# A change to a kernel

A Trainium2 kernel in Tile. Each change is traced through the code before it is run; then its result is given, and at the end why.

## The inputs

From the reference program:

~~~python
kernel_name = 'mk_xattn_ffn_d1_seqx_r4_a1f975'
~~~

The reference program's inputs, by name, type and shape:

~~~text
x: float32 [4, 512, 512]
ctx_1024: float32 [4, 512, 256]
L0_xattn_Wq: float32 [512, 512]
L0_xattn_bq: float32 [512]
L0_xattn_Wk: float32 [256, 512]
L0_xattn_bk: float32 [512]
L0_xattn_Wv: float32 [256, 512]
L0_xattn_bv: float32 [512]
L0_xattn_Wkv_dca: float32 [256, 1024]
L0_xattn_bkv_dca: float32 [1024]
L0_xattn_qn_w: float32 [32]
L0_xattn_qn_b: float32 [32]
L0_xattn_kn_w: float32 [32]
L0_xattn_kn_b: float32 [32]
L0_xattn_kn_dca_w: float32 [32]
L0_xattn_kn_dca_b: float32 [32]
L0_xattn_Wo: float32 [512, 512]
L0_xattn_bo: float32 [512]
L0_ffn_gate_w: float32 [64, 512]
L0_ffn_w_gate: float32 [64, 352, 512]
L0_ffn_w_up: float32 [64, 352, 512]
L0_ffn_w_down: float32 [64, 512, 352]
L0_ffn_sh_gate: float32 [704, 512]
L0_ffn_sh_up: float32 [704, 512]
L0_ffn_sh_down: float32 [512, 704]
~~~

## The kernel

This version passes the check below.

~~~python
from contextlib import ExitStack
import concourse.bass as bass
import concourse.tile as tile
from concourse import mybir
from concourse.masks import make_identity, make_upper_triangular
from concourse._compat import with_exitstack
F32 = mybir.dt.float32
I32 = mybir.dt.int32
U32 = mybir.dt.uint32
AF = mybir.ActivationFunctionType
ALU = mybir.AluOpType
AX = mybir.AxisListType
P = 128
B, S, D = 4, 512, 512
SC, KD = 512, 256
DCA = 16
SM = SC - DCA
H, HD = 16, 32
NT = B * S // P
TB = S // P
NC = D // P
E, F, TOPK = 64, 352, 6
CAP = 2 * ((B * S * TOPK + E - 1) // E)
CT = CAP // P
NCOL = E * CT
NSLOT = P * NCOL
FS = 704
FC = [(0, 128), (128, 128), (256, 96)]
FSC = [(i * P, min(P, FS - i * P)) for i in range((FS + P - 1) // P)]
SCALE = HD ** -0.5
LN_EPS, QK_EPS = 1e-5, 1e-6
FAR = float(1 << 20)
@with_exitstack
def xattn_moe_kernel(ctx, tc, a, out):
    nc = tc.nc
    const = ctx.enter_context(tc.tile_pool(name="const", bufs=1))
    keep = ctx.enter_context(tc.tile_pool(name="keep", bufs=1))
    dram = ctx.enter_context(tc.tile_pool(name="dram", bufs=1, space=bass.MemoryType.DRAM))
    h2_d = dram.tile([B * S, D], F32, name="h2_d")
    list_d = dram.tile([NSLOT, 1], I32, name="list_d")
    eo_d = dram.tile([NSLOT, D], F32, name="eo_d")
    acc = keep.tile([P, NT, D], F32, name="acc")
    for t in range(TB):
        nc.sync.dma_start(acc[:, t, :], a["x"][t * P:(t + 1) * P, :])
    ident = const.tile([P, P], F32, name="ident")
    make_identity(nc, ident)
    before = const.tile([P, P], F32, name="before")
    make_upper_triangular(nc, before, val=1.0, diag=False)
    ones = const.tile([P, P], F32, name="ones")
    nc.gpsimd.memset(ones, 1.0)
    mhalf = const.tile([P, H], F32, name="mhalf")
    nc.gpsimd.memset(mhalf, -0.5)
    expert_id = const.tile([P, E], F32, name="expert_id")
    nc.gpsimd.iota(expert_id, pattern=[[1, E]], base=0, channel_multiplier=0,
                   allow_small_or_imprecise_dtypes=True)
    slot0 = const.tile([P, E], F32, name="slot0")
    nc.gpsimd.iota(slot0, pattern=[[CT, E]], base=0, channel_multiplier=0,
                   allow_small_or_imprecise_dtypes=True)
    token_id = const.tile([P, NT], I32, name="token_id")
    nc.gpsimd.iota(token_id, pattern=[[P, NT]], base=0, channel_multiplier=1)
    zero_i = const.tile([P, NCOL], I32, name="zero_i")
    nc.gpsimd.memset(zero_i, 0)
    nc.gpsimd.dma_start(list_d.rearrange("(p c) o -> p (c o)", p=P), zero_i)
    slots = keep.tile([P, NT, TOPK], F32, name="slots")
    slot_put = keep.tile([P, NT, TOPK], I32, name="slot_put")
    slot_get = keep.tile([P, NT, TOPK], I32, name="slot_get")
    top_w = keep.tile([P, NT, TOPK], F32, name="top_w")
    taken = keep.tile([P, E], F32, name="taken")
    nc.gpsimd.memset(taken, 0.0)
    def rstd_of(pool, var, n, eps, tag):
        ve = pool.tile([P, n], F32, tag=tag + "_ve", name=tag + "_ve")
        nc.vector.tensor_scalar(ve, var, eps, None, ALU.add)
        r = pool.tile([P, n], F32, tag=tag + "_r", name=tag + "_r")
        nc.gpsimd.tensor_tensor(r, ve, mhalf[:, :n], ALU.pow)
        return r
    def layernorm(pool, dst, src, tag):
        st = pool.tile([P, 6], F32, tag=tag + "_st", name=tag + "_st")
        nc.vector.bn_stats(st, src)
        mv = pool.tile([P, 2], F32, tag=tag + "_mv", name=tag + "_mv")
        nc.vector.bn_aggr(mv, st)
        r = rstd_of(pool, mv[:, 1:2], 1, LN_EPS, tag)
        nc.vector.tensor_scalar(dst, src, mv[:, 0:1], r, ALU.subtract, ALU.mult)
    with ExitStack() as att:
        wts = att.enter_context(tc.tile_pool(name="wts", bufs=1))
        kvp = att.enter_context(tc.tile_pool(name="kvp", bufs=2))
        w2 = att.enter_context(tc.tile_pool(name="w2", bufs=2))
        small = att.enter_context(tc.tile_pool(name="small", bufs=4))
        ps_s = att.enter_context(tc.tile_pool(name="ps_s", bufs=2, space=bass.MemoryType.PSUM))
        ps_t = att.enter_context(tc.tile_pool(name="ps_t", bufs=2, space=bass.MemoryType.PSUM))
        ps_m = att.enter_context(tc.tile_pool(name="ps_m", bufs=2, space=bass.MemoryType.PSUM))
        wq = wts.tile([P, NC, D], F32, name="wq")
        wkv = wts.tile([P, KD // P, 2 * D], F32, name="wkv")
        wdca = wts.tile([P, KD // P, 2 * D], F32, name="wdca")
        wo = wts.tile([P, NC, D], F32, name="wo")
        gate = wts.tile([P, NC, E], F32, name="gate")
        bq = wts.tile([P, D], F32, name="bq")
        bo = wts.tile([P, D], F32, name="bo")
        bkv = wts.tile([P, 2 * D], F32, name="bkv")
        btail = wts.tile([P, 2 * D], F32, name="btail")
        lnp = wts.tile([P, 6, HD], F32, name="lnp")
        nc.sync.dma_start(wkv, a["wkv"].rearrange("(c p) n -> p c n", p=P))
        nc.sync.dma_start(bkv, a["bkv"].partition_broadcast(P))
        nc.scalar.dma_start(wdca, a["wdca"].rearrange("(c p) n -> p c n", p=P))
        tail = SM % P
        nc.scalar.dma_start(btail[:tail, :], a["bkv"].partition_broadcast(tail))
        nc.scalar.dma_start(btail[tail:, :], a["bdca"].partition_broadcast(P - tail))
        for i, n in enumerate(("qn_w", "qn_b", "kn_w", "kn_b")):
            nc.scalar.dma_start(lnp[:, i, :], a[n].partition_broadcast(P))
        for i, (n, m) in enumerate((("kn_w", "kn_dca_w"), ("kn_b", "kn_dca_b"))):
            nc.scalar.dma_start(lnp[:tail, 4 + i, :], a[n].partition_broadcast(tail))
            nc.scalar.dma_start(lnp[tail:, 4 + i, :], a[m].partition_broadcast(P - tail))
        nc.sync.dma_start(wq, a["wq"].rearrange("(c p) n -> p c n", p=P))
        nc.sync.dma_start(bq, a["bq"].partition_broadcast(P))
        nc.sync.dma_start(wo, a["wo"].rearrange("(c p) n -> p c n", p=P))
        nc.sync.dma_start(bo, a["bo"].partition_broadcast(P))
        nc.sync.dma_start(gate, a["gate_wT"].rearrange("(c p) n -> p c n", p=P))
        lnq = wts.tile([P, 2, HD], F32, name="lnq")
        nc.vector.tensor_scalar(lnq, lnp[:, 0:2, :], SCALE, None, ALU.mult)
        def transposed(dst, src, n):
            tp = ps_t.tile([P, n, P], F32, tag="tp", name="tp")
            for c in range(n):
                nc.tensor.transpose(tp[:, c, :], src[:, c * P:(c + 1) * P], ident)
            nc.scalar.copy(dst, tp)
        def head_norm(dst, src, w, b):
            def heads(v):
                return v.unsqueeze(2).to_broadcast([P, H, HD])
            def lanes(v):
                return v.unsqueeze(1).to_broadcast([P, H, HD])
            mean = small.tile([P, H], F32, tag="hn_mean", name="hn_mean")
            nc.vector.tensor_reduce(mean, src, AX.X, ALU.add)
            nc.vector.tensor_scalar(mean, mean, 1.0 / HD, None, ALU.mult)
            cen = w2.tile([P, H, HD], F32, tag="hn_cen", name="hn_cen")
            nc.vector.tensor_tensor(cen, src, heads(mean), ALU.subtract)
            sq = w2.tile([P, H, HD], F32, tag="hn_sq", name="hn_sq")
            nc.gpsimd.tensor_tensor(sq, cen, cen, ALU.mult)
            var = small.tile([P, H], F32, tag="hn_var", name="hn_var")
            nc.vector.tensor_reduce(var, sq, AX.X, ALU.add)
            nc.vector.tensor_scalar(var, var, 1.0 / HD, None, ALU.mult)
            r = rstd_of(small, var, H, QK_EPS, "hn")
            nc.vector.tensor_tensor(sq, cen, heads(r), ALU.mult)
            nc.gpsimd.tensor_tensor(cen, sq, lanes(w), ALU.mult)
            nc.gpsimd.tensor_tensor(dst, cen, lanes(b), ALU.add)
        def context_tile(b, i, kT, kv):
            y = w2.tile([P, KD], F32, tag="y", name="y")
            nc.sync.dma_start(y, a["ctx"][b * SC + i * P:b * SC + (i + 1) * P, :])
            last = i == SC // P - 1
            yT = w2.tile([P, KD // P, P], F32, tag="yT", name="yT")
            transposed(yT, y, KD // P)
            parts = [(yT, wkv)]
            if last:
                yD = w2.tile([P, KD // P, P], F32, tag="yD", name="yD", bufs=1)
                nc.gpsimd.memset(yD, 0.0)
                nc.gpsimd.tensor_copy(yD[:, :, tail:], yT[:, :, tail:])
                yM = w2.tile([P, KD // P, P], F32, tag="yM", name="yM", bufs=1)
                nc.gpsimd.memset(yM, 0.0)
                nc.gpsimd.tensor_copy(yM[:, :, :tail], yT[:, :, :tail])
                parts = [(yM, wkv), (yD, wdca)]
            for n in range(2):
                pk = ps_m.tile([P, D], F32, tag="mm", name="pk")
                steps = [(l[:, c, :], r[:, c, n * D:(n + 1) * D]) for l, r in parts for c in range(KD // P)]
                for s, (l, r) in enumerate(steps):
                    nc.tensor.matmul(pk, l, r, start=s == 0, stop=s == len(steps) - 1)
                nc.vector.tensor_tensor(kv[:, i, n * D:(n + 1) * D], pk,
                                        (btail if last else bkv)[:, n * D:(n + 1) * D], ALU.add)
            kn = w2.tile([P, D], F32, tag="kn", name="kn")
            k = kv[:, i, :].rearrange("p (h t d) -> p h t d", h=H, t=2)[:, :, 0, :]
            j = 4 if last else 2
            head_norm(kn.rearrange("p (h d) -> p h d", h=H), k, lnp[:, j, :], lnp[:, j + 1, :])
            transposed(kT[:, :, i * P:(i + 1) * P], kn, NC)
        def query_tile(t):
            xn = w2.tile([P, D], F32, tag="xn", name="xn")
            layernorm(small, xn, acc[:, t, :], "ln1")
            nc.gpsimd.tensor_tensor(acc[:, t, :], acc[:, t, :], bo, ALU.add)
            xnT = w2.tile([P, NC, P], F32, tag="T", name="xnT", bufs=3)
            transposed(xnT, xn, NC)
            pq = ps_m.tile([P, D], F32, tag="mm", name="pq")
            for c in range(NC):
                nc.tensor.matmul(pq, xnT[:, c, :], wq[:, c, :], start=c == 0, stop=c == NC - 1)
            q = w2.tile([P, D], F32, tag="q", name="q")
            nc.vector.tensor_tensor(q, pq, bq, ALU.add)
            qn = w2.tile([P, D], F32, tag="qn", name="qn")
            head_norm(qn.rearrange("p (h d) -> p h d", h=H), q.rearrange("p (h d) -> p h d", h=H),
                      lnq[:, 0, :], lnq[:, 1, :])
            qT = w2.tile([P, NC, P], F32, tag="qT", name="qT")
            transposed(qT, qn, NC)
            return qT
        def attend(t, qT, kT, kv):
            pc = ps_m.tile([P, D], F32, tag="mm", name="pc")
            sums = small.tile([P, H], F32, tag="sums", name="sums")
            for h0 in range(0, H, 2):
                ps = ps_s.tile([P, 2, SC], F32, tag="ps", name="ps")
                for i in range(2):
                    r0 = HD * ((h0 + i) % 4)
                    c = (h0 + i) // 4
                    nc.tensor.matmul(ps[:, i, :], qT[r0:r0 + HD, c, :], kT[r0:r0 + HD, c, :],
                                     start=True, stop=True)
                nm = small.tile([P, 2], F32, tag="nm", name="nm")
                nc.vector.tensor_reduce(nm, ps[:, :, :SM], AX.X, ALU.max, negate=True)
                nd = small.tile([P, 2], F32, tag="nd", name="nd")
                nc.vector.tensor_reduce(nd, ps[:, :, SM:], AX.X, ALU.max, negate=True)
                pr = w2.tile([P, 2, SC], F32, tag="pr", name="pr")
                for i in range(2):
                    nc.scalar.activation(pr[:, i, :SM], ps[:, i, :SM], AF.Exp, bias=nm[:, i:i + 1],
                                         accum_out=sums[:, h0 + i:h0 + i + 1])
                sh = small.tile([P, 2, DCA], F32, tag="sh", name="sh")
                nc.vector.tensor_tensor(sh, ps[:, :, SM:], nd.unsqueeze(2).to_broadcast([P, 2, DCA]), ALU.add)
                ed = small.tile([P, 2, DCA], F32, tag="ed", name="ed")
                nc.scalar.activation(ed, sh, AF.Exp)
                sd = small.tile([P, 2], F32, tag="sd", name="sd")
                nc.vector.tensor_reduce(sd, ed, AX.X, ALU.add)
                rd = small.tile([P, 2], F32, tag="rd", name="rd")
                nc.vector.reciprocal(rd, sd)
                fd = small.tile([P, 2], F32, tag="fd", name="fd")
                nc.vector.tensor_tensor(fd, rd, sums[:, h0:h0 + 2], ALU.mult)
                nc.vector.tensor_tensor(pr[:, :, SM:], ed, fd.unsqueeze(2).to_broadcast([P, 2, DCA]), ALU.mult)
                for i in range(2):
                    h = h0 + i
                    tp = ps_t.tile([P, SC // P, P], F32, tag="tp", name="tp")
                    for c in range(SC // P):
                        nc.tensor.transpose(tp[:, c, :], pr[:, i, c * P:(c + 1) * P], ident)
                    pT = w2.tile([P, SC // P, P], F32, tag="pT", name="pT")
                    if i:
                        nc.scalar.copy(pT, tp)
                    else:
                        nc.vector.tensor_copy(pT, tp)
                    for c in range(SC // P):
                        v0 = h * 2 * HD + HD
                        nc.tensor.matmul(pc[:, h * HD:(h + 1) * HD], pT[:, c, :], kv[:, c, v0:v0 + HD],
                                         start=c == 0, stop=c == SC // P - 1)
            rs = small.tile([P, H], F32, tag="rs", name="rs")
            nc.vector.reciprocal(rs, sums)
            cx = w2.tile([P, H, HD], F32, tag="cx", name="cx")
            nc.vector.tensor_tensor(cx, pc.rearrange("p (h d) -> p h d", h=H),
                                    rs.unsqueeze(2).to_broadcast([P, H, HD]), ALU.mult)
            cT = w2.tile([P, NC, P], F32, tag="T", name="cT", bufs=3)
            transposed(cT, cx.rearrange("p h d -> p (h d)"), NC)
            po = ps_m.tile([P, D], F32, tag="mm", name="po")
            for c in range(NC):
                nc.tensor.matmul(po, cT[:, c, :], wo[:, c, :], start=c == 0, stop=c == NC - 1)
            nc.vector.tensor_tensor(acc[:, t, :], po, acc[:, t, :], ALU.add)
        def route(t):
            h2 = w2.tile([P, D], F32, tag="h2", name="h2")
            layernorm(small, h2, acc[:, t, :], "ln2")
            nc.sync.dma_start(h2_d[t * P:(t + 1) * P, :], h2)
            hT = w2.tile([P, NC, P], F32, tag="T", name="hT", bufs=3)
            transposed(hT, h2, NC)
            pl = ps_m.tile([P, D], F32, tag="mm", name="pl")
            for c in range(NC):
                nc.tensor.matmul(pl[:, :E], hT[:, c, :], gate[:, c, :],
                                 start=c == 0, stop=c == NC - 1)
            nm = small.tile([P, 1], F32, tag="r_nm", name="r_nm")
            nc.vector.tensor_reduce(nm, pl[:, :E], AX.X, ALU.max, negate=True)
            ex = small.tile([P, E], F32, tag="r_ex", name="r_ex")
            se = small.tile([P, 1], F32, tag="r_se", name="r_se")
            nc.scalar.activation(ex, pl[:, :E], AF.Exp, bias=nm, accum_out=se)
            re = small.tile([P, 1], F32, tag="r_re", name="r_re")
            nc.vector.reciprocal(re, se)
            nc.vector.tensor_scalar(ex, ex, re, None, ALU.mult)
            top = small.tile([P, 8], F32, tag="r_top", name="r_top")
            nc.vector.max(top, ex)
            ti = small.tile([P, 8], U32, tag="r_ti", name="r_ti")
            nc.vector.max_index(ti, top, ex)
            tf = small.tile([P, 8], F32, tag="r_tf", name="r_tf")
            nc.vector.tensor_copy(tf, ti)
            ws = small.tile([P, 1], F32, tag="r_ws", name="r_ws")
            nc.vector.tensor_reduce(ws, top[:, :TOPK], AX.X, ALU.add)
            nc.vector.tensor_scalar(ws, ws, 1e-20, None, ALU.add)
            rw = small.tile([P, 1], F32, tag="r_rw", name="r_rw")
            nc.vector.reciprocal(rw, ws)
            hot = w2.tile([P, TOPK, E], F32, tag="r_hot", name="r_hot")
            nc.vector.tensor_tensor(hot, expert_id.unsqueeze(1).to_broadcast([P, TOPK, E]),
                                    tf[:, :TOPK].unsqueeze(2).to_broadcast([P, TOPK, E]), ALU.is_equal)
            goes = small.tile([P, E], F32, tag="r_goes", name="r_goes")
            nc.vector.tensor_reduce(goes, hot.rearrange("p k e -> p e k"), AX.X, ALU.add)
            pp = ps_m.tile([P, D], F32, tag="mm", name="pp")
            nc.tensor.matmul(pp[:, :E], before, goes, start=True, stop=False)
            nc.tensor.matmul(pp[:, :E], ones, taken, start=False, stop=True)
            nc.vector.tensor_tensor(taken, taken, goes, ALU.add)
            sl = small.tile([P, E], F32, tag="r_sl", name="r_sl")
            nc.vector.scalar_tensor_tensor(sl, pp[:, :E], float(NCOL), slot0, ALU.mult, ALU.add)
            for c in range(1, CT + 1):
                st = small.tile([P, E], F32, tag="r_st", name="r_st")
                nc.vector.tensor_scalar(st, pp[:, :E], float(c * P), FAR if c == CT else float(1 - P * NCOL),
                                        ALU.is_ge, ALU.mult)
                nc.vector.tensor_tensor(sl, sl, st, ALU.add)
            nc.vector.tensor_tensor(hot, hot, sl.unsqueeze(1).to_broadcast([P, TOPK, E]), ALU.mult)
            nc.vector.tensor_reduce(slots[:, t, :], hot, AX.X, ALU.add)
            nc.vector.tensor_copy(slot_put[:, t, :], slots[:, t, :])
            nc.vector.tensor_scalar(slot_get[:, t, :], slots[:, t, :], float(NSLOT - 1), None, ALU.min)
            has = small.tile([P, TOPK], F32, tag="r_has", name="r_has")
            nc.vector.tensor_scalar(has, slots[:, t, :], float(NSLOT), rw, ALU.is_lt, ALU.mult)
            nc.vector.tensor_tensor(top_w[:, t, :], top[:, :TOPK], has, ALU.mult)
            for k in range(TOPK):
                nc.gpsimd.indirect_dma_start(
                    out=list_d[:, :],
                    out_offset=bass.IndirectOffsetOnAxis(ap=slot_put[:, t, k:k + 1], axis=0),
                    in_=token_id[:, t:t + 1], in_offset=None,
                    bounds_check=NSLOT - 1, oob_is_err=False)
        kvs = {}
        def new_context(b):
            kvs[b] = (kvp.tile([P, NC, SC], F32, tag="kT", name="kT"),
                      kvp.tile([P, SC // P, 2 * D], F32, tag="kv", name="kv"))
        new_context(0)
        for i in range(SC // P):
            context_tile(0, i, *kvs[0])
        for b in range(B):
            if b + 1 < B:
                new_context(b + 1)
                for t in range((b + 1) * TB, (b + 2) * TB):
                    nc.sync.dma_start(acc[:, t, :], a["x"][t * P:(t + 1) * P, :])
            for i in range(TB):
                t = b * TB + i
                qT = query_tile(t)
                attend(t, qT, *kvs[b])
                route(t)
                if b + 1 < B:
                    context_tile(b + 1, i, *kvs[b + 1])
    swp = ctx.enter_context(tc.tile_pool(name="swp", bufs=1))
    ewp = ctx.enter_context(tc.tile_pool(name="ewp", bufs=2))
    m2 = ctx.enter_context(tc.tile_pool(name="m2", bufs=2))
    cgp = ctx.enter_context(tc.tile_pool(name="cgp", bufs=6))
    ps_x = ctx.enter_context(tc.tile_pool(name="ps_x", bufs=2, space=bass.MemoryType.PSUM))
    ps_g = ctx.enter_context(tc.tile_pool(name="ps_g", bufs=2, space=bass.MemoryType.PSUM))
    ps_d = ctx.enter_context(tc.tile_pool(name="ps_d", bufs=2, space=bass.MemoryType.PSUM))
    sgT = swp.tile([P, NC, FS], F32, name="sgT")
    suT = swp.tile([P, NC, FS], F32, name="suT")
    sdT = swp.tile([P, len(FSC), D], F32, name="sdT")
    nc.sync.dma_start(sgT, a["sh_gateT"].rearrange("(c p) n -> p c n", p=P))
    nc.sync.dma_start(suT, a["sh_upT"].rearrange("(c p) n -> p c n", p=P))
    nfull = FS // P
    nc.sync.dma_start(sdT[:, :nfull, :], a["sh_downT"][:nfull * P, :].rearrange("(c p) n -> p c n", p=P))
    nc.sync.dma_start(sdT[:FS - nfull * P, nfull, :], a["sh_downT"][nfull * P:, :])
    lists = swp.tile([P, NCOL], I32, name="lists")
    nc.gpsimd.dma_start(lists, list_d.rearrange("(p c) o -> p (c o)", p=P))
    def swiglu(hid, fc, f0, fn, wg, wu, xT, n):
        pg = ps_g.tile([P, 512], F32, tag="pg", name="pg")
        pu = ps_g.tile([P, 512], F32, tag="pu", name="pu")
        for dst, w in ((pg, wg), (pu, wu)):
            for c in range(NC):
                nc.tensor.matmul(dst[:fn, :n], w[:, c, f0:f0 + fn], xT[:, c, :],
                                 start=c == 0, stop=c == NC - 1)
        sg = m2.tile([P, 512], F32, tag="sg", name="sg")
        nc.scalar.activation(sg[:fn, :n], pg[:fn, :n], AF.Silu)
        nc.vector.tensor_tensor(hid[:fn, fc, :n], sg[:fn, :n], pu[:fn, :n], ALU.mult)
    def down(hid, chunks, wd, m):
        pd = ps_d.tile([P, D], F32, tag="pd", name="pd")
        for fc, (f0, fn) in enumerate(chunks):
            nc.tensor.matmul(pd, hid[:fn, fc, m * P:(m + 1) * P], wd[:fn, fc, :],
                             start=fc == 0, stop=fc == len(chunks) - 1)
        return pd
    def shared(b):
        hin = m2.tile([P, TB, D], F32, tag="hin", name="hin", bufs=1)
        nc.sync.dma_start(hin, h2_d[b * S:(b + 1) * S, :].rearrange("(m p) n -> p m n", p=P))
        xT = m2.tile([P, NC, S], F32, tag="sxT", name="sxT", bufs=1)
        for d in range(NC):
            tp = ps_x.tile([P, 512], F32, tag="tx", name="tx")
            for m in range(TB):
                nc.tensor.transpose(tp[:, m * P:(m + 1) * P], hin[:, m, d * P:(d + 1) * P], ident)
            nc.vector.tensor_copy(xT[:, d, :], tp)
        hid = m2.tile([P, len(FSC), 512], F32, tag="hid", name="hid", bufs=1)
        for fc, (f0, fn) in enumerate(FSC):
            swiglu(hid, fc, f0, fn, sgT, suT, xT, S)
        for m in range(TB):
            pd = down(hid, FSC, sdT, m)
            t = b * TB + m
            nc.vector.tensor_tensor(acc[:, t, :], pd, acc[:, t, :], ALU.add)
    def fetch(e):
        wg = ewp.tile([P, NC, F], F32, tag="wg", name="wg")
        nc.sync.dma_start(wg, a["w_gate"][e])
        wu = ewp.tile([P, NC, F], F32, tag="wu", name="wu")
        nc.sync.dma_start(wu, a["w_up"][e])
        wd = ewp.tile([P, len(FC), D], F32, tag="wd", name="wd")
        nf = F // P
        nc.sync.dma_start(wd[:, :nf, :], a["w_down"][e, :nf * P, :].rearrange("(c p) n -> p c n", p=P))
        nc.sync.dma_start(wd[:F - nf * P, nf, :], a["w_down"][e, nf * P:, :])
        xg = []
        for c in range(CT):
            x = m2.tile([P, D], F32, tag=f"xg{c}", name=f"xg{c}")
            nc.gpsimd.indirect_dma_start(
                out=x[:, :], out_offset=None, in_=h2_d[:, :],
                in_offset=bass.IndirectOffsetOnAxis(ap=lists[:, e * CT + c:e * CT + c + 1], axis=0))
            xg.append(x)
        return wg, wu, wd, xg
    def expert(e, wg, wu, wd, xg):
        xT = m2.tile([P, NC, CAP], F32, tag="xT", name="xT")
        for d in range(NC):
            tp = ps_x.tile([P, 512], F32, tag="tx", name="tx")
            for c in range(CT):
                nc.tensor.transpose(tp[:, c * P:(c + 1) * P], xg[c][:, d * P:(d + 1) * P], ident)
            nc.vector.tensor_copy(xT[:, d, :], tp[:, :CAP])
        hid = m2.tile([P, len(FC), CAP], F32, tag="ehid", name="ehid")
        for fc, (f0, fn) in enumerate(FC):
            swiglu(hid, fc, f0, fn, wg, wu, xT, CAP)
        eo = m2.tile([P, CT, D], F32, tag="eo", name="eo")
        for m in range(CT):
            pd = down(hid, FC, wd, m)
            nc.scalar.copy(eo[:, m, :], pd)
        nc.sync.dma_start(eo_d.rearrange("(p c) n -> p c n", p=P)[:, e * CT:(e + 1) * CT, :], eo)
    held = fetch(0)
    shared(0)
    shared(1)
    for e in range(E):
        ready = held
        if e + 1 < E:
            held = fetch(e + 1)
        expert(e, *ready)
    for b in range(B):
        if b >= 2:
            shared(b)
    for t in range(NT):
        for k in range(TOPK):
            g = cgp.tile([P, D], F32, tag="g", name="g")
            nc.gpsimd.indirect_dma_start(
                out=g[:, :], out_offset=None, in_=eo_d[:, :],
                in_offset=bass.IndirectOffsetOnAxis(ap=slot_get[:, t, k:k + 1], axis=0))
            nc.vector.scalar_tensor_tensor(acc[:, t, :], g, top_w[:, t, k:k + 1], acc[:, t, :],
                                           ALU.mult, ALU.add)
        nc.sync.dma_start(out[t * P:(t + 1) * P, :], acc[:, t, :])
def kernel(**inputs):
    import numpy as np
    import concourse.bacc as bacc
    from concourse.bass_utils import run_bass_kernel_spmd
    i = {n: np.asarray(v) for n, v in inputs.items()}
    x_, f_ = "L0_xattn_", "L0_ffn_"
    def head_major(w):
        s = w.shape[:-1]
        return np.swapaxes(w.reshape(s + (2, H, HD)), -3, -2).reshape(s + (2 * D,))
    def experts(w):
        return w.reshape(E, F, NC, P).transpose(0, 3, 2, 1)
    host = {
        "x": i["x"].reshape(B * S, D),
        "ctx": i["ctx_1024"].reshape(B * SC, KD),
        "wq": i[x_ + "Wq"], "bq": i[x_ + "bq"],
        "wkv": np.concatenate([i[x_ + "Wk"], i[x_ + "Wv"]], axis=1),
        "bkv": np.concatenate([i[x_ + "bk"], i[x_ + "bv"]]),
        "wdca": head_major(i[x_ + "Wkv_dca"]), "bdca": head_major(i[x_ + "bkv_dca"]),
        "wo": i[x_ + "Wo"], "bo": i[x_ + "bo"],
        "gate_wT": i[f_ + "gate_w"].T,
        "w_gate": experts(i[f_ + "w_gate"]), "w_up": experts(i[f_ + "w_up"]),
        "w_down": i[f_ + "w_down"].transpose(0, 2, 1),
        "sh_gateT": i[f_ + "sh_gate"].T, "sh_upT": i[f_ + "sh_up"].T, "sh_downT": i[f_ + "sh_down"].T,
    }
    for n in ("qn_w", "qn_b", "kn_w", "kn_b", "kn_dca_w", "kn_dca_b"):
        host[n] = i[x_ + n]
    nc = bacc.Bacc("TRN2", target_bir_lowering=False, num_devices=1)
    arrays, aps = {}, {}
    for n, v in host.items():
        v = np.ascontiguousarray(v)
        arrays[f"in_{n}"] = v
        aps[n] = nc.dram_tensor(f"in_{n}", v.shape, mybir.dt.from_np(v.dtype), kind="ExternalInput").ap()
    out = nc.dram_tensor("out", (B * S, D), F32, kind="ExternalOutput").ap()
    with tile.TileContext(nc) as tc:
        xattn_moe_kernel(tc, aps, out)
    r = run_bass_kernel_spmd(nc, [arrays], core_ids=[0])
    return r.results[0]["out"].reshape(B, S, D)
~~~

## The check

Each version is built for the chip and then run in the instruction-level simulator with its race detector on. The run must end, and the outputs must be finite and agree with the reference within bounds. A version can fail by a data race, a semaphore race, a deadlock, NaN or inf, wrong values, a read of memory that it has not written, or a refusal by the build. The simulator fills memory that was never written with NaN and refuses most reads of bytes that still belong to an earlier tile. Tile gives a tile its slot at its first write; tiles of one tag take their slots in the order in which the code first writes them, while other ready work may be reordered; a deadlock over slots is found when the kernel is built.

## Change 1, to the kernel above

~~~diff
--- before.py
+++ after.py
@@ -29,6 +29,7 @@
 FSC = [(i * P, min(P, FS - i * P)) for i in range((FS + P - 1) // P)]
 SCALE = HD ** -0.5
 LN_EPS, QK_EPS = 1e-5, 1e-6
+BEFORE = 2
 FAR = float(1 << 20)
 @with_exitstack
 def xattn_moe_kernel(ctx, tc, a, out):
@@ -61,8 +62,6 @@
     zero_i = const.tile([P, NCOL], I32, name="zero_i")
     nc.gpsimd.memset(zero_i, 0)
     nc.gpsimd.dma_start(list_d.rearrange("(p c) o -> p (c o)", p=P), zero_i)
-    slots = keep.tile([P, NT, TOPK], F32, name="slots")
-    slot_put = keep.tile([P, NT, TOPK], I32, name="slot_put")
     slot_get = keep.tile([P, NT, TOPK], I32, name="slot_get")
     top_w = keep.tile([P, NT, TOPK], F32, name="top_w")
     taken = keep.tile([P, E], F32, name="taken")
@@ -87,7 +86,8 @@
         small = att.enter_context(tc.tile_pool(name="small", bufs=4))
         ps_s = att.enter_context(tc.tile_pool(name="ps_s", bufs=2, space=bass.MemoryType.PSUM))
         ps_t = att.enter_context(tc.tile_pool(name="ps_t", bufs=2, space=bass.MemoryType.PSUM))
-        ps_m = att.enter_context(tc.tile_pool(name="ps_m", bufs=2, space=bass.MemoryType.PSUM))
+        ps_c = att.enter_context(tc.tile_pool(name="ps_c", bufs=1, space=bass.MemoryType.PSUM))
+        ps_m = att.enter_context(tc.tile_pool(name="ps_m", bufs=1, space=bass.MemoryType.PSUM))
         wq = wts.tile([P, NC, D], F32, name="wq")
         wkv = wts.tile([P, KD // P, 2 * D], F32, name="wkv")
         wdca = wts.tile([P, KD // P, 2 * D], F32, name="wdca")
@@ -133,16 +133,20 @@
             nc.vector.tensor_tensor(cen, src, heads(mean), ALU.subtract)
             sq = w2.tile([P, H, HD], F32, tag="hn_sq", name="hn_sq")
             nc.gpsimd.tensor_tensor(sq, cen, cen, ALU.mult)
+            yield
             var = small.tile([P, H], F32, tag="hn_var", name="hn_var")
             nc.vector.tensor_reduce(var, sq, AX.X, ALU.add)
             nc.vector.tensor_scalar(var, var, 1.0 / HD, None, ALU.mult)
             r = rstd_of(small, var, H, QK_EPS, "hn")
+            yield
             nc.vector.tensor_tensor(sq, cen, heads(r), ALU.mult)
             nc.gpsimd.tensor_tensor(cen, sq, lanes(w), ALU.mult)
             nc.gpsimd.tensor_tensor(dst, cen, lanes(b), ALU.add)
+            yield
         def context_tile(b, i, kT, kv):
             y = w2.tile([P, KD], F32, tag="y", name="y")
             nc.sync.dma_start(y, a["ctx"][b * SC + i * P:b * SC + (i + 1) * P, :])
+            yield
             last = i == SC // P - 1
             yT = w2.tile([P, KD // P, P], F32, tag="yT", name="yT")
             transposed(yT, y, KD // P)
@@ -155,6 +159,7 @@
                 nc.gpsimd.memset(yM, 0.0)
                 nc.gpsimd.tensor_copy(yM[:, :, :tail], yT[:, :, :tail])
                 parts = [(yM, wkv), (yD, wdca)]
+            yield
             for n in range(2):
                 pk = ps_m.tile([P, D], F32, tag="mm", name="pk")
                 steps = [(l[:, c, :], r[:, c, n * D:(n + 1) * D]) for l, r in parts for c in range(KD // P)]
@@ -162,97 +167,98 @@
                     nc.tensor.matmul(pk, l, r, start=s == 0, stop=s == len(steps) - 1)
                 nc.vector.tensor_tensor(kv[:, i, n * D:(n + 1) * D], pk,
                                         (btail if last else bkv)[:, n * D:(n + 1) * D], ALU.add)
+                yield
             kn = w2.tile([P, D], F32, tag="kn", name="kn")
             k = kv[:, i, :].rearrange("p (h t d) -> p h t d", h=H, t=2)[:, :, 0, :]
             j = 4 if last else 2
-            head_norm(kn.rearrange("p (h d) -> p h d", h=H), k, lnp[:, j, :], lnp[:, j + 1, :])
+            yield from head_norm(kn.rearrange("p (h d) -> p h d", h=H), k, lnp[:, j, :], lnp[:, j + 1, :])
             transposed(kT[:, :, i * P:(i + 1) * P], kn, NC)
-        def query_tile(t):
+        def query_tile(t, qT):
             xn = w2.tile([P, D], F32, tag="xn", name="xn")
             layernorm(small, xn, acc[:, t, :], "ln1")
             nc.gpsimd.tensor_tensor(acc[:, t, :], acc[:, t, :], bo, ALU.add)
+            yield
             xnT = w2.tile([P, NC, P], F32, tag="T", name="xnT", bufs=3)
             transposed(xnT, xn, NC)
+            yield
             pq = ps_m.tile([P, D], F32, tag="mm", name="pq")
             for c in range(NC):
                 nc.tensor.matmul(pq, xnT[:, c, :], wq[:, c, :], start=c == 0, stop=c == NC - 1)
             q = w2.tile([P, D], F32, tag="q", name="q")
             nc.vector.tensor_tensor(q, pq, bq, ALU.add)
             qn = w2.tile([P, D], F32, tag="qn", name="qn")
-            head_norm(qn.rearrange("p (h d) -> p h d", h=H), q.rearrange("p (h d) -> p h d", h=H),
-                      lnq[:, 0, :], lnq[:, 1, :])
-            qT = w2.tile([P, NC, P], F32, tag="qT", name="qT")
+            yield from head_norm(qn.rearrange("p (h d) -> p h d", h=H), q.rearrange("p (h d) -> p h d", h=H),
+                                 lnq[:, 0, :], lnq[:, 1, :])
             transposed(qT, qn, NC)
-            return qT
-        def attend(t, qT, kT, kv):
-            pc = ps_m.tile([P, D], F32, tag="mm", name="pc")
-            sums = small.tile([P, H], F32, tag="sums", name="sums")
-            for h0 in range(0, H, 2):
-                ps = ps_s.tile([P, 2, SC], F32, tag="ps", name="ps")
-                for i in range(2):
-                    r0 = HD * ((h0 + i) % 4)
-                    c = (h0 + i) // 4
-                    nc.tensor.matmul(ps[:, i, :], qT[r0:r0 + HD, c, :], kT[r0:r0 + HD, c, :],
-                                     start=True, stop=True)
-                nm = small.tile([P, 2], F32, tag="nm", name="nm")
-                nc.vector.tensor_reduce(nm, ps[:, :, :SM], AX.X, ALU.max, negate=True)
-                nd = small.tile([P, 2], F32, tag="nd", name="nd")
-                nc.vector.tensor_reduce(nd, ps[:, :, SM:], AX.X, ALU.max, negate=True)
-                pr = w2.tile([P, 2, SC], F32, tag="pr", name="pr")
-                for i in range(2):
-                    nc.scalar.activation(pr[:, i, :SM], ps[:, i, :SM], AF.Exp, bias=nm[:, i:i + 1],
-                                         accum_out=sums[:, h0 + i:h0 + i + 1])
-                sh = small.tile([P, 2, DCA], F32, tag="sh", name="sh")
-                nc.vector.tensor_tensor(sh, ps[:, :, SM:], nd.unsqueeze(2).to_broadcast([P, 2, DCA]), ALU.add)
-                ed = small.tile([P, 2, DCA], F32, tag="ed", name="ed")
-                nc.scalar.activation(ed, sh, AF.Exp)
-                sd = small.tile([P, 2], F32, tag="sd", name="sd")
-                nc.vector.tensor_reduce(sd, ed, AX.X, ALU.add)
-                rd = small.tile([P, 2], F32, tag="rd", name="rd")
-                nc.vector.reciprocal(rd, sd)
-                fd = small.tile([P, 2], F32, tag="fd", name="fd")
-                nc.vector.tensor_tensor(fd, rd, sums[:, h0:h0 + 2], ALU.mult)
-                nc.vector.tensor_tensor(pr[:, :, SM:], ed, fd.unsqueeze(2).to_broadcast([P, 2, DCA]), ALU.mult)
-                for i in range(2):
-                    h = h0 + i
-                    tp = ps_t.tile([P, SC // P, P], F32, tag="tp", name="tp")
-                    for c in range(SC // P):
-                        nc.tensor.transpose(tp[:, c, :], pr[:, i, c * P:(c + 1) * P], ident)
-                    pT = w2.tile([P, SC // P, P], F32, tag="pT", name="pT")
-                    if i:
-                        nc.scalar.copy(pT, tp)
-                    else:
-                        nc.vector.tensor_copy(pT, tp)
-                    for c in range(SC // P):
-                        v0 = h * 2 * HD + HD
-                        nc.tensor.matmul(pc[:, h * HD:(h + 1) * HD], pT[:, c, :], kv[:, c, v0:v0 + HD],
-                                         start=c == 0, stop=c == SC // P - 1)
-            rs = small.tile([P, H], F32, tag="rs", name="rs")
+        def scores(qT, kT, j):
+            ps = ps_s.tile([P, 2, SC], F32, tag="ps", name="ps")
+            for i in range(2):
+                c, r = divmod(2 * j + i, H // NC)
+                r0 = r * HD
+                nc.tensor.matmul(ps[:, i, :], qT[r0:r0 + HD, c, :], kT[r0:r0 + HD, c, :],
+                                 start=True, stop=True)
+            nm = small.tile([P, 2], F32, tag="nm", name="nm")
+            nc.vector.tensor_reduce(nm, ps[:, :, :SM], AX.X, ALU.max, negate=True)
+            nd = small.tile([P, 2], F32, tag="nd", name="nd")
+            nc.vector.tensor_reduce(nd, ps[:, :, SM:], AX.X, ALU.max, negate=True)
+            pr = w2.tile([P, 2, SC], F32, tag="pr", name="pr", bufs=3)
+            sums = small.tile([P, 2, 2], F32, tag="sums", name="sums")
+            for i in range(2):
+                nc.scalar.activation(pr[:, i, :SM], ps[:, i, :SM], AF.Exp, bias=nm[:, i:i + 1],
+                                     accum_out=sums[:, 0, i:i + 1])
+            sh = small.tile([P, 2, DCA], F32, tag="sh", name="sh")
+            nc.vector.tensor_tensor(sh, ps[:, :, SM:], nd.unsqueeze(2).to_broadcast([P, 2, DCA]), ALU.add)
+            nc.scalar.activation(pr[:, :, SM:], sh, AF.Exp)
+            return pr, sums
+        def normalize(pr, sums):
+            nc.vector.tensor_reduce(sums[:, 1, :], pr[:, :, SM:], AX.X, ALU.add)
+            rs = small.tile([P, 2, 2], F32, tag="rs", name="rs")
             nc.vector.reciprocal(rs, sums)
-            cx = w2.tile([P, H, HD], F32, tag="cx", name="cx")
-            nc.vector.tensor_tensor(cx, pc.rearrange("p (h d) -> p h d", h=H),
-                                    rs.unsqueeze(2).to_broadcast([P, H, HD]), ALU.mult)
-            cT = w2.tile([P, NC, P], F32, tag="T", name="cT", bufs=3)
-            transposed(cT, cx.rearrange("p h d -> p (h d)"), NC)
+            for i in range(2):
+                nc.vector.tensor_scalar(pr[:, i, :SM], pr[:, i, :SM], rs[:, 0, i:i + 1], None, ALU.mult)
+            nc.vector.tensor_tensor(pr[:, :, SM:], pr[:, :, SM:],
+                                    rs[:, 1, :].unsqueeze(2).to_broadcast([P, 2, DCA]), ALU.mult)
+        def turned(pr):
+            pT = []
+            for i in range(2):
+                tp = ps_t.tile([P, SC // P, P], F32, tag="tp", name="tp")
+                for c in range(SC // P):
+                    nc.tensor.transpose(tp[:, c, :], pr[:, i, c * P:(c + 1) * P], ident)
+                pT.append(w2.tile([P, SC // P, P], F32, tag="pT", name="pT", bufs=3))
+                if i:
+                    nc.scalar.copy(pT[i], tp)
+                else:
+                    nc.vector.tensor_copy(pT[i], tp)
+            return pT
+        def values(pc, pT, kv, j):
+            for i in range(2):
+                h = 2 * j + i
+                c0, r = divmod(h, H // NC)
+                v0 = h * 2 * HD + HD
+                for c in range(SC // P):
+                    nc.tensor.matmul(pc[r * HD:(r + 1) * HD, c0, :], kv[:, c, v0:v0 + HD], pT[i][:, c, :],
+                                     start=c == 0, stop=c == SC // P - 1)
+        def finish(t, cT):
             po = ps_m.tile([P, D], F32, tag="mm", name="po")
             for c in range(NC):
                 nc.tensor.matmul(po, cT[:, c, :], wo[:, c, :], start=c == 0, stop=c == NC - 1)
             nc.vector.tensor_tensor(acc[:, t, :], po, acc[:, t, :], ALU.add)
-        def route(t):
             h2 = w2.tile([P, D], F32, tag="h2", name="h2")
             layernorm(small, h2, acc[:, t, :], "ln2")
             nc.sync.dma_start(h2_d[t * P:(t + 1) * P, :], h2)
+            yield
             hT = w2.tile([P, NC, P], F32, tag="T", name="hT", bufs=3)
             transposed(hT, h2, NC)
+            yield
             pl = ps_m.tile([P, D], F32, tag="mm", name="pl")
             for c in range(NC):
-                nc.tensor.matmul(pl[:, :E], hT[:, c, :], gate[:, c, :],
-                                 start=c == 0, stop=c == NC - 1)
+                nc.tensor.matmul(pl[:, :E], hT[:, c, :], gate[:, c, :], start=c == 0, stop=c == NC - 1)
             nm = small.tile([P, 1], F32, tag="r_nm", name="r_nm")
             nc.vector.tensor_reduce(nm, pl[:, :E], AX.X, ALU.max, negate=True)
             ex = small.tile([P, E], F32, tag="r_ex", name="r_ex")
             se = small.tile([P, 1], F32, tag="r_se", name="r_se")
             nc.scalar.activation(ex, pl[:, :E], AF.Exp, bias=nm, accum_out=se)
+            yield
             re = small.tile([P, 1], F32, tag="r_re", name="r_re")
             nc.vector.reciprocal(re, se)
             nc.vector.tensor_scalar(ex, ex, re, None, ALU.mult)
@@ -262,11 +268,6 @@
             nc.vector.max_index(ti, top, ex)
             tf = small.tile([P, 8], F32, tag="r_tf", name="r_tf")
             nc.vector.tensor_copy(tf, ti)
-            ws = small.tile([P, 1], F32, tag="r_ws", name="r_ws")
-            nc.vector.tensor_reduce(ws, top[:, :TOPK], AX.X, ALU.add)
-            nc.vector.tensor_scalar(ws, ws, 1e-20, None, ALU.add)
-            rw = small.tile([P, 1], F32, tag="r_rw", name="r_rw")
-            nc.vector.reciprocal(rw, ws)
             hot = w2.tile([P, TOPK, E], F32, tag="r_hot", name="r_hot")
             nc.vector.tensor_tensor(hot, expert_id.unsqueeze(1).to_broadcast([P, TOPK, E]),
                                     tf[:, :TOPK].unsqueeze(2).to_broadcast([P, TOPK, E]), ALU.is_equal)
@@ -275,6 +276,12 @@
             pp = ps_m.tile([P, D], F32, tag="mm", name="pp")
             nc.tensor.matmul(pp[:, :E], before, goes, start=True, stop=False)
             nc.tensor.matmul(pp[:, :E], ones, taken, start=False, stop=True)
+            ws = small.tile([P, 1], F32, tag="r_ws", name="r_ws")
+            nc.vector.tensor_reduce(ws, top[:, :TOPK], AX.X, ALU.add)
+            nc.vector.tensor_scalar(ws, ws, 1e-20, None, ALU.add)
+            rw = small.tile([P, 1], F32, tag="r_rw", name="r_rw")
+            nc.vector.reciprocal(rw, ws)
+            yield
             nc.vector.tensor_tensor(taken, taken, goes, ALU.add)
             sl = small.tile([P, E], F32, tag="r_sl", name="r_sl")
             nc.vector.scalar_tensor_tensor(sl, pp[:, :E], float(NCOL), slot0, ALU.mult, ALU.add)
@@ -284,37 +291,86 @@
                                         ALU.is_ge, ALU.mult)
                 nc.vector.tensor_tensor(sl, sl, st, ALU.add)
             nc.vector.tensor_tensor(hot, hot, sl.unsqueeze(1).to_broadcast([P, TOPK, E]), ALU.mult)
-            nc.vector.tensor_reduce(slots[:, t, :], hot, AX.X, ALU.add)
-            nc.vector.tensor_copy(slot_put[:, t, :], slots[:, t, :])
-            nc.vector.tensor_scalar(slot_get[:, t, :], slots[:, t, :], float(NSLOT - 1), None, ALU.min)
+            slot = small.tile([P, TOPK], F32, tag="r_slot", name="r_slot")
+            nc.vector.tensor_reduce(slot, hot, AX.X, ALU.add)
+            put = small.tile([P, TOPK], I32, tag="r_put", name="r_put")
+            nc.vector.tensor_copy(put, slot)
+            nc.vector.tensor_scalar(slot_get[:, t, :], slot, float(NSLOT - 1), None, ALU.min)
             has = small.tile([P, TOPK], F32, tag="r_has", name="r_has")
-            nc.vector.tensor_scalar(has, slots[:, t, :], float(NSLOT), rw, ALU.is_lt, ALU.mult)
+            nc.vector.tensor_scalar(has, slot, float(NSLOT), rw, ALU.is_lt, ALU.mult)
             nc.vector.tensor_tensor(top_w[:, t, :], top[:, :TOPK], has, ALU.mult)
+            yield
             for k in range(TOPK):
                 nc.gpsimd.indirect_dma_start(
                     out=list_d[:, :],
-                    out_offset=bass.IndirectOffsetOnAxis(ap=slot_put[:, t, k:k + 1], axis=0),
+                    out_offset=bass.IndirectOffsetOnAxis(ap=put[:, k:k + 1], axis=0),
                     in_=token_id[:, t:t + 1], in_offset=None,
                     bounds_check=NSLOT - 1, oob_is_err=False)
-        kvs = {}
-        def new_context(b):
-            kvs[b] = (kvp.tile([P, NC, SC], F32, tag="kT", name="kT"),
-                      kvp.tile([P, SC // P, 2 * D], F32, tag="kv", name="kv"))
-        new_context(0)
-        for i in range(SC // P):
-            context_tile(0, i, *kvs[0])
-        for b in range(B):
-            if b + 1 < B:
-                new_context(b + 1)
-                for t in range((b + 1) * TB, (b + 2) * TB):
-                    nc.sync.dma_start(acc[:, t, :], a["x"][t * P:(t + 1) * P, :])
-            for i in range(TB):
-                t = b * TB + i
-                qT = query_tile(t)
-                attend(t, qT, *kvs[b])
-                route(t)
+        def new_context():
+            return (kvp.tile([P, NC, SC], F32, tag="kT", name="kT"),
+                    kvp.tile([P, SC // P, 2 * D], F32, tag="kv", name="kv"))
+        def new_query():
+            return w2.tile([P, NC, P], F32, tag="qT", name="qT")
+        def run(gens):
+            left = []
+            for g in gens:
+                try:
+                    next(g)
+                    left.append(g)
+                except StopIteration:
+                    pass
+            return left
+        kvs = {0: new_context()}
+        qTs = {0: new_query()}
+        side = [context_tile(0, i, *kvs[0]) for i in range(SC // P)] + [query_tile(0, qTs[0])]
+        while side:
+            side = run(side)
+        NJ = H // 2
+        units = [(t, j) for t in range(NT) for j in range(NJ)]
+        made = {}
+        AHEAD = 2
+        def make(u):
+            t, j = units[u]
+            made[u] = scores(qTs[t], kvs[t // TB][0], j)
+        for u in range(AHEAD):
+            make(u)
+        normalize(*made[0])
+        ask, side = [], []
+        for u, (t, j) in enumerate(units):
+            b, i = divmod(t, TB)
+            if j == 0:
+                pc = ps_c.tile([P, NC, P], F32, tag="pc", name="pc")
                 if b + 1 < B:
-                    context_tile(b + 1, i, *kvs[b + 1])
+                    if i == 0:
+                        kvs[b + 1] = new_context()
+                        for tn in range((b + 1) * TB, (b + 2) * TB):
+                            nc.sync.dma_start(acc[:, tn, :], a["x"][tn * P:(tn + 1) * P, :])
+                    side.append(context_tile(b + 1, i, *kvs[b + 1]))
+                if t + 1 < NT:
+                    qTs[t + 1] = new_query()
+                    ask = [query_tile(t + 1, qTs[t + 1])]
+            pT = turned(made.pop(u)[0])
+            if j == NJ - AHEAD:
+                while ask:
+                    ask = run(ask)
+                if i == TB - 1:
+                    while side:
+                        side = run(side)
+            if u + AHEAD < len(units):
+                make(u + AHEAD)
+            if u + 1 < len(units):
+                normalize(*made[u + 1])
+            values(pc, pT, kvs[b][1], j)
+            ask = run(ask)
+            side = run(side)
+            if j == NJ - 1:
+                cT = w2.tile([P, NC, P], F32, tag="T", name="cT", bufs=3)
+                nc.vector.tensor_copy(cT, pc)
+                while side:
+                    side = run(side)
+                side = [finish(t, cT)]
+        while side:
+            side = run(side)
     swp = ctx.enter_context(tc.tile_pool(name="swp", bufs=1))
     ewp = ctx.enter_context(tc.tile_pool(name="ewp", bufs=2))
     m2 = ctx.enter_context(tc.tile_pool(name="m2", bufs=2))
@@ -351,6 +407,7 @@
     def shared(b):
         hin = m2.tile([P, TB, D], F32, tag="hin", name="hin", bufs=1)
         nc.sync.dma_start(hin, h2_d[b * S:(b + 1) * S, :].rearrange("(m p) n -> p m n", p=P))
+        yield
         xT = m2.tile([P, NC, S], F32, tag="sxT", name="sxT", bufs=1)
         for d in range(NC):
             tp = ps_x.tile([P, 512], F32, tag="tx", name="tx")
@@ -359,12 +416,14 @@
             nc.vector.tensor_copy(xT[:, d, :], tp)
         hid = m2.tile([P, len(FSC), 512], F32, tag="hid", name="hid", bufs=1)
         for fc, (f0, fn) in enumerate(FSC):
+            yield
             swiglu(hid, fc, f0, fn, sgT, suT, xT, S)
         for m in range(TB):
+            yield
             pd = down(hid, FSC, sdT, m)
             t = b * TB + m
             nc.vector.tensor_tensor(acc[:, t, :], pd, acc[:, t, :], ALU.add)
-    def fetch(e):
+    def weights(e):
         wg = ewp.tile([P, NC, F], F32, tag="wg", name="wg")
         nc.sync.dma_start(wg, a["w_gate"][e])
         wu = ewp.tile([P, NC, F], F32, tag="wu", name="wu")
@@ -373,6 +432,8 @@
         nf = F // P
         nc.sync.dma_start(wd[:, :nf, :], a["w_down"][e, :nf * P, :].rearrange("(c p) n -> p c n", p=P))
         nc.sync.dma_start(wd[:F - nf * P, nf, :], a["w_down"][e, nf * P:, :])
+        return wg, wu, wd
+    def tokens(e):
         xg = []
         for c in range(CT):
             x = m2.tile([P, D], F32, tag=f"xg{c}", name=f"xg{c}")
@@ -380,42 +441,58 @@
                 out=x[:, :], out_offset=None, in_=h2_d[:, :],
                 in_offset=bass.IndirectOffsetOnAxis(ap=lists[:, e * CT + c:e * CT + c + 1], axis=0))
             xg.append(x)
-        return wg, wu, wd, xg
-    def expert(e, wg, wu, wd, xg):
+        return xg
+    def turned_tokens(xg):
         xT = m2.tile([P, NC, CAP], F32, tag="xT", name="xT")
         for d in range(NC):
             tp = ps_x.tile([P, 512], F32, tag="tx", name="tx")
             for c in range(CT):
                 nc.tensor.transpose(tp[:, c * P:(c + 1) * P], xg[c][:, d * P:(d + 1) * P], ident)
             nc.vector.tensor_copy(xT[:, d, :], tp[:, :CAP])
+        return xT
+    held = weights(0)
+    for b in range(BEFORE):
+        for _ in shared(b):
+            pass
+    xg = {e: tokens(e) for e in range(2)}
+    xT = turned_tokens(xg.pop(0))
+    for e in range(E):
+        (wg, wu, wd), xT_e = held, xT
+        if e + 1 < E:
+            held = weights(e + 1)
+        if e + 2 < E:
+            xg[e + 2] = tokens(e + 2)
         hid = m2.tile([P, len(FC), CAP], F32, tag="ehid", name="ehid")
         for fc, (f0, fn) in enumerate(FC):
-            swiglu(hid, fc, f0, fn, wg, wu, xT, CAP)
+            swiglu(hid, fc, f0, fn, wg, wu, xT_e, CAP)
+        if e + 1 < E:
+            xT = turned_tokens(xg.pop(e + 1))
         eo = m2.tile([P, CT, D], F32, tag="eo", name="eo")
         for m in range(CT):
             pd = down(hid, FC, wd, m)
             nc.scalar.copy(eo[:, m, :], pd)
         nc.sync.dma_start(eo_d.rearrange("(p c) n -> p c n", p=P)[:, e * CT:(e + 1) * CT, :], eo)
-    held = fetch(0)
-    shared(0)
-    shared(1)
-    for e in range(E):
-        ready = held
-        if e + 1 < E:
-            held = fetch(e + 1)
-        expert(e, *ready)
-    for b in range(B):
-        if b >= 2:
-            shared(b)
-    for t in range(NT):
-        for k in range(TOPK):
-            g = cgp.tile([P, D], F32, tag="g", name="g")
-            nc.gpsimd.indirect_dma_start(
-                out=g[:, :], out_offset=None, in_=eo_d[:, :],
-                in_offset=bass.IndirectOffsetOnAxis(ap=slot_get[:, t, k:k + 1], axis=0))
-            nc.vector.scalar_tensor_tensor(acc[:, t, :], g, top_w[:, t, k:k + 1], acc[:, t, :],
-                                           ALU.mult, ALU.add)
-        nc.sync.dma_start(out[t * P:(t + 1) * P, :], acc[:, t, :])
+    def combine(tiles):
+        for t in tiles:
+            for k in range(TOPK):
+                g = cgp.tile([P, D], F32, tag="g", name="g")
+                nc.gpsimd.indirect_dma_start(
+                    out=g[:, :], out_offset=None, in_=eo_d[:, :],
+                    in_offset=bass.IndirectOffsetOnAxis(ap=slot_get[:, t, k:k + 1], axis=0))
+                nc.vector.scalar_tensor_tensor(acc[:, t, :], g, top_w[:, t, k:k + 1], acc[:, t, :],
+                                               ALU.mult, ALU.add)
+                if k == TOPK - 1:
+                    nc.sync.dma_start(out[t * P:(t + 1) * P, :], acc[:, t, :])
+                yield
+    early = combine(range(BEFORE * TB))
+    for b in range(BEFORE, B):
+        for n, _ in enumerate(shared(b)):
+            for _ in range(4):
+                next(early, None)
+    for _ in early:
+        pass
+    for _ in combine(range(BEFORE * TB, NT)):
+        pass
 def kernel(**inputs):
     import numpy as np
     import concourse.bacc as bacc
~~~

### Trace

**Step 1. The diff in order.**
- `BEFORE = 2` is new. `slots` and `slot_put` become the per-tile `small` tags `r_slot` and `r_put`.
- PSUM: `ps_c` (bufs=1) is new, and `ps_m` drops from 2 to 1.
- `head_norm`, `context_tile` and `query_tile` become generators with `yield` points; `qT` is passed in.
- `attend` splits into `scores`, `normalize`, `turned` and `values`. The tag `pr` gets bufs=3, `pT` gets bufs=3, and `sums` is `[P, 2, 2]`. `pc` is now `[P, NC, P]`, transposed.
- `finish` joins the output projection to routing; `pp` lives across a `yield`.
- The driver: `run`, a prologue with five generators, units `(t, j)`, `AHEAD = 2`.
- The second half: `shared` is a generator, `fetch` splits into `weights` and `tokens`, `turned_tokens` runs one expert early, and `combine` interleaves with `shared(2)` and `shared(3)`.

**Step 2. PSUM space.** `ps` is 2 x 512 fp32, two banks, times bufs=2: 4 banks. `tp` takes 2, `pc` 1, `mm` 1. The sum is 8 banks, exactly the size given in the Trainium skill's page on PSUM. It fits.

**Step 3. Does the transposed value product land in the right place?** For h=0, `divmod(0, 4)` gives c0=0, r=0. For h=5 it gives (1, 1), partitions 32..63, column block 1. For h=15 it gives (3, 3), partitions 96..127. Channel h*32+d equals c0*128 + r*32 + d, which is the row order of `wo[:, c, :]`. The stationary operand is `kv[:, c, v0:v0 + HD]` (128 x 32) and the moving one is `pT[i][:, c, :]` (128 x 128), so the output is 32 x 128. That matches. `start` for h=4 clears the written bits of quadrant 0 in the bank, but h=0 has closed its sum by then and its data stays (the Trainium skill, PSUM, says that bits are cleared and data is not).

**Step 4. Normalization.** `normalize` reduces `pr[:, :, SM:]` into `sums[:, 1, :]`, takes the reciprocal of all four values, and scales both parts. Both softmaxes then have sum 1, as before. `sums[:, 0, i]` is written by `accum_out` for i=0 and 1, so all four values exist before `nc.vector.reciprocal(rs, sums)`.

**Step 5. Prologue, list of generators.** `side = [context_tile(0, i, *kvs[0]) for i in range(SC // P)] + [query_tile(0, qTs[0])]` holds contexts 0, 1, 2, 3 and one query. `run` advances each by one `next`, so the code order is by rounds:
- Round 1: the DMAs into y0, y1, y2, y3; the query's layernorm.
- Round 2: transposes and `nc.scalar.copy(dst, tp)` into yT0, yT1, yT2, yT3; then xnT.
- Round 3: `pk` for n=0 of contexts 0, 1, 2, 3; then `pq`.
- Round 4: `pk` for n=1 of contexts 0, 1, 2, 3.

In the version before, one context finished completely before the next began.

**Step 6. Does the `y` tag stand the lockstep?** `w2` has bufs=2, so y2 needs y0 free. The only readers of y0 are its transposes in round 2. They need y0, `ident` and the first `tp` slot, and nothing of y2. Since ready work may move ahead, the DMA of y2 waits and then goes on.

**Step 7. Does the `yT` tag stand it?** `yT = w2.tile([P, KD // P, P], F32, tag="yT", name="yT")` also has 2 slots. yT0 and yT1 take them. The copy into yT2 needs the release of yT0 or yT1.
- The readers of yT0 come from `parts = [(yT, wkv)]` inside `for n in range(2)`, with a `yield` after each n. The last reader is the matmul of pk(0, n=1) in round 4.
- The last reader of yT1 is pk(1, n=1), also in round 4.

So yT2 waits on pk(0, n=1) at the earliest.

**Step 8. Can pk(0, n=1) be brought forward?** Its tile has tag `mm` in `ps_m`, bufs=1. In code order the first writes of that tag are pk(0,0), pk(1,0), pk(2,0), pk(3,0), pq, pk(0,1), and so on. First writes of one tag keep this order. Therefore pk(0,1) is written after pk(2,0). The first matmul of pk(2,0) has `l[:, c, :]` from yT2 as its operand, so it needs the copy into yT2.

The chain closes: copy into yT2 -> slot of yT0 -> matmul pk(0,1) -> first write of pk(2,0) -> copy into yT2. Going through yT1 gives the same ring, since pk(1,1) is later still. More `mm` slots would not open it, because the order of first writes is what binds. Reordering other ready work does not help either, as every link is a data read, a release, or tag order.

**Step 9. Is there a way out through context 3?** Context 3 uses yM and yD in its products, but it too must first fill yT3 by `transposed(yT, y, KD // P)`, which comes after yT2 in the tag. No release of yT0 arises there. The ring stands.

**Step 10. Steady-state loop, `pp` held over a `yield`.** For a tile t+1 with t+1 < 12, at j=3 `finish` writes `pp` and then the context step writes pk n=1, while the readers of `pp` follow at j=4. The readers (`sl`, `st`) need only `pp`, `goes`, `taken`, `slot0` and their own `small` tags; none needs that pk. One `mm` slot makes pk wait, without a ring. Here only one context runs at a time, so at most one yT is live across the two n.

**Step 11. `head_norm` tags in lockstep.** `hn_cen` and `hn_sq` have 2 slots for five users. cen0 is released after `r` and the last gpsimd operations of its own generator. `hn_var`, `hn_ve` and `hn_r` put index 0 before index 2, so no link points back. This one only serializes.

**Step 12. Second half.** Per tag `xg{c}` the loop has e+1 and e+2 live. The gathers of e+2 reuse the slots of e, already transposed by `turned_tokens`. `early` combines tiles 0..7, whose shared parts were added before the experts; it runs after all `eo_d` writes in code. `shared(2)` and `shared(3)` touch tiles 8..15. No conflict shows.

**Step 13. Weighing.** The arithmetic, PSUM space and later pipeline hold. The prologue has a slot ring between `yT` (2 slots, four contexts in step) and the order of `mm`. It depends on no timing and is met at build time, before any value is computed. The forecast is a deadlock found when the kernel is built.

Verdict before the run: it deadlocks (chance of passing: 4 in 100).

### Result

The version deadlocked.

~~~text
DeadlockException: Deadlock detected!
Tile yD_2017 (needed by I-2018, InstMemset from kernel.py::156) is waiting for a slot of tag 'yD' (without tag= or offset=, a tile's tag is its name) of pool 'w2' (bufs=1); all of that tag's slots are held by yD_194.
Tile yM_2020 (needed by I-2021, InstMemset from kernel.py::159) is waiting for a slot of tag 'yM' (without tag= or offset=, a tile's tag is its name) of pool 'w2' (bufs=1); all of that tag's slots are held by yM_197.
Tile xn_882 (needed by I-891, InstTensorScalarPtr from kernel.py::81) is waiting for a slot of tag 'xn' (without tag= or offset=, a tile's tag is its name) of pool 'w2' (bufs=2); all of that tag's slots are held by xn_163, xn_454.
Tile ln1_mv_2989 (needed by I-2990, InstBNStatsAggregate from kernel.py::79) is waiting for a slot of tag 'ln1_mv' (without tag= or offset=, a tile's tag is its name) of pool 'small' (bufs=4); all of that tag's slots are held by ln1_mv_1407, ln1_mv_1929, ln1_mv_2467, ln1_mv_885.
Tile yT_184 (needed by I-188, InstTensorCopy from kernel.py::123) is waiting for a slot of tag 'yT' (without tag= or offset=, a tile's tag is its name) of pool 'w2' (bufs=2); all of that tag's slots are held by yT_174, yT_179.
Tile tp_201 (needed by I-202, InstMatmult from kernel.py::122) is waiting for a slot of tag 'tp' (without tag= or offset=, a tile's tag is its name) of pool 'ps_t' (bufs=2); all of that tag's slots are held by tp_185, tp_190.
Tile y_1432 (needed by I-1433, InstDMACopy from kernel.py::148) is waiting for a slot of tag 'y' (without tag= or offset=, a tile's tag is its name) of pool 'w2' (bufs=2); all of that tag's slots are held by y_465, y_910.
Tile ln1_st_5091 (needed by I-5092, InstBNStats from kernel.py::77) is waiting for a slot of tag 'ln1_st' (without tag= or offset=, a tile's tag is its name) of pool 'small' (bufs=4); all of that tag's slots are held by ln1_st_2987, ln1_st_3509, ln1_st_4031, ln1_st_4569.
[cut]
~~~

## Trying a fix

Steps 7 and 8 found this ring. yT_184, written by the copy at kernel.py::123, waits on yT_174 and yT_179, which contexts 0 and 1 hold until second `mm` products queued behind yT_184's own. A repair must keep at most two prologue contexts in step; pairs cost no SBUF.

~~~diff
--- before.py
+++ after.py
@@ -323,7 +323,9 @@
         kvs = {0: new_context()}
         qTs = {0: new_query()}
-        side = [context_tile(0, i, *kvs[0]) for i in range(SC // P)] + [query_tile(0, qTs[0])]
-        while side:
-            side = run(side)
+        side = [query_tile(0, qTs[0])]
+        for i in range(0, SC // P, 2):
+            side += [context_tile(0, n, *kvs[0]) for n in range(i, i + 2)]
+            while side:
+                side = run(side)
         NJ = H // 2
         units = [(t, j) for t in range(NT) for j in range(NJ)]
~~~

Each pair puts two tiles in `yT`, and both second products precede the next pair's copies, so no release points forward. With the query first, the third `hn_cen` and `hn_sq` users also follow its last reads. No space is added, and PSUM stays at 8 banks. The remaining risk is a fault the ring hid: `pp` held over a `yield` with one `mm` slot. Chance of passing: 88 in 100.

The patched version passed the check.

The run confirms that pairs open the ring and that no second fault of this check lay behind it; the patched version was not run on a chip. The patch cures the fault. In code order, contexts 2 and 3 are no longer interleaved with the first pair and the query. "A repair must keep at most two prologue contexts in step" is too strong: by the code, four `yT` slots would also open the ring, though that was not run.

## Why change 1 failed

The rule is that a slot must be released by work that does not itself need, directly or through other tiles, the first write of the tile that waits for that slot. It comes from the stated Tile behaviour: a tile takes its slot at its first write, and first writes of one tag keep code order.

Before the change each `context_tile` call ran to its end, so both n passes had read its `yT` before the next context filled one. Two slots were enough.

On a chip. The build stops while the instructions are being ordered, so no program exists and nothing reaches a chip.

The trace in hindsight. Steps 5 to 8 decided it: the rounds, the two `yT` slots, the `mm` order and the closed chain. Recounted, the PSUM banks are 4 + 2 + 1 + 1 = 8.

The deadlock settles that ready work could not be reordered out of the ring. The patched version leaves the steady loop untouched and passes, so it bears out step 10: `pp` may cross a `yield` with one `mm` slot. Step 11 is not tested in its own form, because the patched version no longer runs five users of the `head_norm` tags together; its claim rests on the code order.

To carry over. When sequential tile work becomes generators run in lockstep, count how many generators hold each tag across a `yield`. If they exceed its slots, check whether the work that releases a slot needs the tile that waits for it, be it through data, through another slot or through the order of first writes of any tag.
